# A change to a kernel

A Trainium2 kernel in raw Bass. Each change is traced through the code before it is run; then its result is given, and at the end why.

## The inputs

From the reference program:

~~~python
kernel_name = 'mk_decoder_postln_d1_seqx_r4_b80d73'
~~~

The reference program's inputs, by name, type and shape:

~~~text
x: float32 [2, 1024, 256]
ctx_1024: float32 [2, 64, 256]
mask_BxS2_ik0: int32 [2, 64]
L0_attn_qkv_w: float32 [768, 256]
L0_attn_qkv_b: float32 [768]
L0_attn_out_w: float32 [256, 256]
L0_attn_out_b: float32 [256]
L0_xattn_Wq: float32 [256, 256]
L0_xattn_Wk: float32 [256, 256]
L0_xattn_Wv: float32 [256, 256]
L0_xattn_Wo: float32 [256, 256]
L0_ffn_router_w: float32 [256, 16]
L0_ffn_router_b: float32 [16]
L0_ffn_w1: float32 [16, 256, 512]
L0_ffn_b1: float32 [16, 512]
L0_ffn_w2: float32 [16, 512, 256]
L0_ffn_b2: float32 [16, 256]
~~~

## The kernel

This version passes the check below. Parts that the changes do not touch are left out, as marked.

~~~python
from contextlib import ExitStack
import concourse.bass as bass
from concourse import mybir
from concourse.alu_op_type import AluOpType as ALU
F32 = mybir.dt.float32
F32R = mybir.dt.float32r
I32 = mybir.dt.int32
U32 = mybir.dt.uint32
ACT = mybir.ActivationFunctionType
AX = mybir.AxisListType
ds = bass.ds
P = 128
B, S, D = 2, 1024, 256
KD = D // P
NT = B * S // P
# ... lines 16 to 23 left out
E, K, I = 16, 4, 512
KI = I // P
CAP = B * S
SLOT = 256
RW = D + 2 * E
YW = D + E
YP = P + E
HOME = D + E
TOKENS = B * S
LEAST = (TOKENS * K) // SLOT
PAIRS_LEAST = LEAST // 2
PAIRS_MOST = (LEAST + E) // 2
NSTEP = 2 * PAIRS_MOST
EPS = 1e-5
NEG = -10000.0
HIDDEN = NEG * 4.0
POOL_SETUP = 30
TABLE_STEPS = 36
LOWEST, TAKEN = -3.0e38, -2.0e38
PAD = 8 - K
KEEP_OK, BV_OK, AL_OK, WVO_OK, VO_OK, TURNED_OK, KT_OK, SETUP_DVE = 2, 4, 5, 6, 8, 15, 17, 20
RAMP = 4
UNROLLED = 8
BIAS = 2
# ... lines 48 to 54 stand in the diff
    return 1 - k if isinstance(k, int) and k < 2 else k
def is_causal(t):
    return isinstance(t, int) and B <= t < 2 * B
def freed(t):
    return t + 1
def upto(t, ahead):
    return min(t + ahead, NT - 1) if isinstance(t, int) else t + ahead
def query_bank(t):
    return 6 if isinstance(t, int) and t < 2 else 4
def score_bank(t, p):
    return 4 if isinstance(t, int) and t == 0 else 2 * p
def at(fn, t, *more):
    return fn(t, t % 2, t // 2, *more)
def pipeline(eng, n, stages, ramp=None, ramp_steps=0, ending=None, unrolled=0, written=0, drain=True):
    depth = max(skew for skew, _ in stages)
    first = max(depth + depth % 2 + 2, unrolled)
    pairs = (n - first - written) // 2
    def static(t):
        for skew, fn in ramp if t < ramp_steps else ending if ending and t > n else stages:
            if 0 <= t - skew < n:
                fn(t - skew, (t - skew) % 2, (t - skew) // 2)
    for t in range(first):
        static(t)
    if pairs > 0:
        with eng.Fori(first // 2, first // 2 + pairs) as i:
            for q in range(2):
                for skew, fn in stages:
                    par = (q - skew) % 2
                    half = (q - skew - par) // 2
                    fn(i * 2 + (q - skew), par, i + half)
    for t in range(first + 2 * max(pairs, 0), n + depth if drain else n + 1):
        static(t)
def pipeline_upto(eng, more, stages, closing={}, begin=EARLY_STEPS):
    depth = max(skew for skew, _ in stages)
    first = EARLY_STEPS + depth + depth % 2 + 2
    for t in range(first):
        for skew, fn in stages:
            if t - skew >= begin:
                fn(t - skew, (t - skew) % 2, (t - skew) // 2)
    with eng.Fori(first // 2, PAIRS_MOST) as i:
        with eng.If(i < more + PAIRS_LEAST):
            for q in range(2):
                for skew, fn in stages:
                    par = (q - skew) % 2
                    fn(i * 2 + (q - skew), par, i + (q - skew - par) // 2)
    for q in range(depth):
        for skew, fn in stages:
            if q < skew:
                par = (q - skew) % 2
                closing.get((fn, skew - q), fn)(more * 2 + (2 * PAIRS_LEAST + q - skew), par, more + (PAIRS_LEAST + (q - skew - par) // 2))
def decoder_layer(nc, x, ctx, mask, qkv_w, qkv_b, out_w, out_b, wq, wk, wv, wo,
# ... lines 106 to 112 left out
    with ExitStack() as stack:
# ... lines 114 to 122 left out
        ps = stack.enter_context(nc.psum_tensor("ps", [P, 8, 512], F32))
# ... lines 124 to 150 left out
        column = sb("column", [P, P])
# ... lines 152 to 155 left out
        early = ExitStack()
        def sbe(name, shape, dt=F32):
            return sb(name, shape, dt, early)
# ... lines 159 to 227 left out
        early.close()
# ... lines 229 to 253 left out
        home_on = sbl("home_on", [P, 2, 2, E + 1])
        home_row = sbl("home_row", [P, 2, 2], U32)
# ... lines 256 to 269 left out
        chosen = sbl("chosen", [P, 2, NT, P], F32R)
        away = sbl("away", [P, 2, NT])
# ... lines 272 to 288 left out
        passed = sem("passed")
# ... lines 290 to 296 left out
        t1 = count("t1"); x1c = count("x1c")
# ... lines 298 to 308 left out
        tb = sem("tb"); tb_ps = sem("tb_ps"); tb_dve = sem("tb_dve"); b1_ok = sem("b1_ok")
# ... lines 310 to 313 left out
        hh = count("hh"); hl = count("hl"); yps = count("yps"); yok = count("yok")
        st_y = [[sem(f"st_y{p}{c}") for c in range(2)] for p in range(2)]
        hh_part = sem("hh_part"); hl_part = sem("hl_part"); yok_part = sem("yok_part")
        hm = count("hm"); hmon = count("hmon"); hmrow = count("hmrow")
        yhh = sem("yhh"); yll = sem("yll"); odd_ok = sem("odd_ok"); sh_in = sem("sh_in"); sh_pe = sem("sh_pe"); sh_act = sem("sh_act"); ld_sum = sem("ld_sum")
        pair_in = [sem(f"pair_in{m}") for m in range(NT // 2)]
        odd_in = [sem(f"odd_in{m}") for m in range(NT // 4)]
        pe_sum = sem("pe_sum"); ebns = sem("ebns"); ebna = sem("ebna"); evar = sem("evar"); erst = sem("erst"); shift_ok = sem("shift_ok"); eb = sem("eb"); eo = sem("eo")
# ... lines 322 to 332 left out
        def store_tiles(q, half, src, a, size):
            q.dma_start(half[a * P:(a + size) * P, :].rearrange("(a p) d -> p a d", p=P), src[:, a:a + size, 0:D]).then_inc(ld_sum, 16)
# ... lines 335 to 337 left out
        def _(sp):
# ... lines 339 to 349 left out
            sp.dma_start(rb[:], router_b.rearrange("(o e) -> o e", o=1).broadcast_to([P, E])).then_inc(ld_r, 16)
            for kc in range(KD):
                sp.dma_start(rw[:, kc], router_w[kc * P:(kc + 1) * P, :]).then_inc(ld_r, 16)
            for s in names:
                sp.sem_inc(s, BIAS)
            for s in (w1h, w1l, w2h, w2l, gtl, hh, hl, hmon):
                sp.sem_inc(s, EARLY_STEPS)
# ... lines 357 to 359 left out
            with sp.Fori(0, E * CAP // (4 * SLOT)) as i:
                sp.dma_start(xg_dram[ds(i * (4 * SLOT), 4 * SLOT), :].rearrange("(g p c) d -> p g c d", g=4, p=P),
                             zeros[:].unsqueeze(1).broadcast_to([P, 4, SLOT // P, RW])).then_inc(ld_zero, 16)
# ... lines 363 to 428 left out
            more = sp.value_load(more_pairs[0:1, 0:1], min_val=0, max_val=PAIRS_MOST - PAIRS_LEAST)
            pipeline_upto(sp, more, [(0, load_step), (1, load_down_step)])
            def load_even(m):
                sp.dma_start(total[:, 2 * m:2 * m + 2], sums[0][m * 2 * P:(m + 1) * 2 * P, :].rearrange("(a p) d -> p a d", p=P)).then_inc(pair_in[m], 16)
            for c in range(2):
                sp.wait_ge(st_y[1][c], more * 16 + 16 * (PAIRS_LEAST - 1))
            for m in range(NT // 4):
                sp.dma_start(total2[:, 4 * m:4 * m + 4], sums[1][m * 4 * P:(m + 1) * 4 * P, :].rearrange("(a p) d -> p a d", p=P)).then_inc(odd_in[m], 16)
            for c in range(2):
                sp.wait_ge(st_y[0][c], more * 16 + 16 * PAIRS_LEAST)
# ... lines 439 to 445 left out
        def _(pool):
# ... lines 447 to 477 left out
            pool.tensor_copy(column[:], column_i[:]).then_inc(c_pool, 1)
# ... lines 479 to 495 left out
            for b in range(B):
                pool.tensor_copy(hide_r[:, b], hide[:, b].unsqueeze(1).broadcast_to([P, KD * HPT, SK])).then_inc(mask_ok, 1)
            pool.wait_ge(c_dve, VO_OK)
            for t in range(NT // 2):
                pool.wait_ge(xT_ps, t + 1)
                pool.tensor_tensor(x_all[:, 2 * t:2 * t + 2, 0:D], x_all[:, 2 * t:2 * t + 2, 0:D], vo[:].unsqueeze(1).broadcast_to([P, 2, D]), ALU.add).then_inc(xres, 1)
# ... lines 502 to 507 left out
            for b in range(B):
                for hc in range(KD):
                    for r in range(2):
                        rows = slice(r * HALF, (r + 1) * HALF)
                        for kb, part in ((kb_h, kt_h), (kb_l, kt_l)):
                            kv = kv_step(pool.tensor_tensor(kb[rows, b * KD + hc], f(part[rows, hc, b * SK:(b + 1) * SK]).unsqueeze(1).broadcast_to([HALF, HPT, SK]),
                                                            blk[rows, r * HPT:(r + 1) * HPT].unsqueeze(2).broadcast_to([HALF, HPT, SK]), ALU.mult), kv)
                for a in range(2):
                    rows = slice(a * SK, (a + 1) * SK)
# ... lines 517 to 519 left out
            def root(t, p, k):
                pool.wait_ge(bna, done(t))
                pool.sem_inc(passed, 1)
# ... lines 523 to 525 left out
            pipeline(pool, NT, [(0, root)])
# ... lines 527 to 540 left out
            def ready(t):
# ... lines 542 to 544 left out
                pool.sem_inc(passed, 1)
            def dispatch(t, p, k):
                ready(t)
                for r in range(K):
                    send(t, p, k, r)
            def dispatch_half(t, p, k):
                ready(t)
                for r in range(K // 2):
                    send(t, p, k, r)
            def dispatch_other(t, p, k):
                for r in range(K // 2, K):
                    send(t, p, k, r)
            def dispatch_first(t, p, k):
                ready(t)
                send(t, p, k, 0)
            def dispatch_rest(t, p, k):
                for r in range(1, K):
                    send(t, p, k, r)
            steady = [(1, causal), (3, root2), (4, dispatch)]
            ending = [(4, dispatch_half), (3, root2), (4, dispatch_other)]
            closing = [(4, dispatch_first), (3, root2), (4, dispatch_rest)]
            pool.wait_ge(ld_zero, 16 * (E * CAP // (4 * SLOT) + 2))
            for t in range(NT + 4):
# ... lines 568 to 583 stand in the diff
                        in_=yb1[:, t, c] if early else yb[:, p, c], in_offset=None, compute_op=ALU.add).then_inc(st_y[p][c], 16)
# ... lines 585 to 593 stand in the diff
                    else:
                        pool.wait_ge(yok, done(t))
                    pool.sem_inc(passed, 1)
                    pool.indirect_dma_start(
                        out=sums[p], out_offset=bass.IndirectOffsetOnAxis(ap=home_row[:, p, c:c + 1], axis=0),
                        in_=yb[:, p, c], in_offset=None, compute_op=ALU.add).then_inc(st_y[p][c], 16)
            pool.wait_ge(tb, 1)
            more = pool.value_load(more_pairs[0:1, 0:1], min_val=0, max_val=PAIRS_MOST - PAIRS_LEAST)
            pipeline_upto(pool, more, [(3, results)], closing={(results, 2): results_halved, (results, 1): no_results}, begin=0)
            for m in range(NT // 2):
                pool.wait_ge(evar, m + 1)
                if m >= 2:
                    pool.wait_ge(eo, 2 * m - 2)
                pool.tensor_tensor(trstd[:, m % 2], tve[:, m % 2], mhalf[:].broadcast_to([P, 2]), ALU.pow).then_inc(erst, 1)
        @block.tensor
        def _(pe):
            def turn(bank, w):
                for kc in range(KD):
                    for ko in range(KD):
                        mm = pe.transpose(ps[:, bank, kc * D + ko * P:kc * D + (ko + 1) * P],
# ... lines 614 to 623 left out
            def values(t):
# ... lines 625 to 628 left out
                for a in range(2):
                    rows = slice((2 * t + a) * P, (2 * t + a + 1) * P)
# ... lines 631 to 745 left out
                    mm = pe.transpose(ps[:, 4 + kt // 4, (kt % 4) * P:(kt % 4 + 1) * P],
                                      prob[:, p, kt * P:(kt + 1) * P], ident[:])
                mm.then_inc(tp, 1)
            def attend(t, p, k):
                pe.wait_ge(ptl, done(t))
                pe.wait_ge(pth, done(t))
                pe.wait_ge(x1c, freed(t))
                b = t // TPB
                for kt in range(TPB):
                    mm = mm3(pe, ps[:, 7, 0:D], pT_h[:, kt], pT_l[:, kt],
                             v_h[:, ds(b * TPB + kt, 1), :].rearrange("p a d -> p (a d)"),
                             v_l[:, ds(b * TPB + kt, 1), :].rearrange("p a d -> p (a d)"), kt == 0, kt == TPB - 1)
                mm.then_inc(o_ps, 1)
            def turn_x1(t, p, k):
                pe.wait_ge(x1, done(t))
                pe.wait_ge(res, done(upto(t, 1)))
                for kc in range(KD):
                    mm = pe.transpose(ps[:, 7, D + kc * P:D + (kc + 1) * P], xs[:, p, kc * P:(kc + 1) * P], ident[:])
                mm.then_inc(t1, 1)
            def cquery(t, p, k):
# ... lines 766 to 771 stand in the diff
                bank = query_bank(t)
                for oc in range(KD):
                    for ic in range(KD):
                        mm = pe.matmul(ps[:, bank, oc * P:(oc + 1) * P], wqT[:, ic, oc * P:(oc + 1) * P],
                                       x1T[:, ic, ds(p * S + tile_of(k) * P, P)], start=ic == 0, stop=ic == KD - 1)
                mm.then_inc(cq_ps, 1)
            def cscores(t, p, k):
                if not (isinstance(t, int) and t < 2):
                    cscores_of(t, p, k)
            def cscores_of(t, p, k):
                if isinstance(t, int) and is_causal(t - 1):
                    pe.wait_ge(first_ok, t - B)
                else:
                    pe.wait_ge(csub, freed(t) + 1)
                for r in range(2):
                    rows = slice(r * HALF, (r + 1) * HALF)
                    pe.matmul(ps[:, r], ones_r[rows], hide_r[rows, p].rearrange("p h k -> p (h k)"), start=True, stop=False)
                pe.wait_ge(cqc, done(t))
                pe.wait_ge(cql, done(t))
                for hc in range(KD):
                    for q, kb in ((cq_h, kb_h), (cq_h, kb_l), (cq_l, kb_h)):
                        for r in range(2):
                            rows = slice(r * HALF, (r + 1) * HALF)
# ... lines 795 to 797 left out
            def cturn_p(t, p, k):
# ... lines 799 to 809 left out
            def cattend_first(t, p, k):
# ... lines 811 to 814 left out
            def cattend_rest(t, p, k):
# ... lines 816 to 819 left out
            def turn_o(t, p, k):
# ... lines 821 to 826 left out
            def turn_shares(half):
                pe.wait_ge(sh_in, half + 1)
                for a in range(2):
                    mm = pe.transpose(ps[:, 0, (half * 2 + a) * P:(half * 2 + a + 1) * P], shares[:, half, a], ident[:])
                mm.then_inc(sh_pe, 1)
            def bias_sums(half):
                pe.wait_ge(sh_act, 2)
                for a in range(2):
                    for i in range(4):
                        rows = slice(2 * E * i, 2 * E * (i + 1))
                        m = i // 2 * (NT // 4) + half * 2 + i % 2
                        mm = pe.matmul(ps[:, m, a * D:(a + 1) * D], shT[rows, half * 2 + a], b2s[rows], start=a == 0, stop=False, skip_group_check=True)
                mm.then_inc(eb, 1)
            def project(t, p, k):
                pe.wait_ge(coca, done(t))
                if isinstance(t, int) and t == 0:
                    pe.wait_ge(x1c, done(NT - 1))
# ... lines 844 to 852 left out
            def positions(t, p, k):
                pe.wait_ge(lmk, done(t))
                pe.wait_ge(lcar, freed(t) + 1)
                pe.wait_ge(coc, done(upto(t, 1)))
                pe.matmul(ps[:, 6, D:D + E], tri_r[:], mk[:, p], start=True, stop=True)
                pe.matmul(ps[:, 6, D + E:D + 2 * E], ones_r[:], mk[:, p], start=True, stop=True).then_inc(pos_ps, 1)
            def last_scores(t, p, k):
                scores(t, p, k)
                if isinstance(t, int) and t == NT - 1:
                    pe.wait_ge(kv_ok, B * (4 * KD + 4))
                    pe.wait_ge(mask_ok, 4 + B)
                    cquery_of(0, 0, 0)
            def last_turn_x1(t, p, k):
                if isinstance(t, int) and t == NT - 2:
                    cscores_of(1, 1, 0)
                if not (isinstance(t, int) and t == NT - 1):
                    turn_x1(t, p, k)
                if isinstance(t, int) and t == NT - 3:
                    cquery_of(1, 1, 0)
                    cscores_of(0, 0, 0)
# ... lines 873 to 880 stand in the diff
                    pe.wait_ge(b1_gel, 1)
                else:
                    pe.wait_ge(gth, done(t - 1))
                for c in range(2):
                    for kc in range(KD):
                        mm = pe.transpose(ps[:, 4, kc * SLOT + c * P:kc * SLOT + (c + 1) * P],
                                          xg[:, p, c, kc * P:(kc + 1) * P], ident[:])
                mm.then_inc(gt, 1)
            def up_early(t, p, k, half):
                if half == 0:
                    pe.wait_ge(gth, done(t))
                    pe.wait_ge(f_w1[p], 16 * k + 16)
                    if t == 0:
                        pe.wait_ge(csub, done(NT - 1))
                    elif t == 1:
                        pe.wait_ge(cpc, done(NT - 1))
                    else:
                        pe.wait_ge(gel, done(t - 2))
                for j in range(half * KI // 2, (half + 1) * KI // 2):
                    for kc in range(KD):
                        mm = pe.matmul(ps[:, 2 * p + half, (j % 2) * SLOT:(j % 2 + 1) * SLOT], w1f[:, p, kc, j * P:(j + 1) * P], gT1[:, p, kc],
                                       start=kc == 0, stop=kc == KD - 1)
                if half == 1:
                    mm.then_inc(hps, 1)
            def down_early(t, p, k, c):
                if c == 0:
# ... lines 907 to 910 left out
                    else:
                        pe.wait_ge(yok, done(t - 1))
# ... lines 913 to 922 left out
            def turn_table():
                pe.wait_ge(tb_dve, TABLE_STEPS)
# ... lines 925 to 935 left out
            at(cturn_p, NT - 1)
            at(turn_early, 0)
            at(turn_o, NT - 2)
            at(up_early, 0, 0)
            at(positions, NT - 3)
            at(project, NT - 2)
            at(cattend_first, NT - 1)
            at(turn_early, 1)
            at(cattend_rest, NT - 1)
            at(up_early, 0, 1)
            at(turn_o, NT - 1)
            at(up_early, 1, 0)
            at(positions, NT - 2)
            at(project, NT - 1)
# ... lines 950 to 952 left out
            at(positions, NT - 1)
# ... lines 954 to 980 left out
            def up(t, p, k):
# ... lines 982 to 987 left out
                if isinstance(t, int) and t == EARLY_STEPS + 1:
                    pe.wait_ge(gth, done(EARLY_STEPS - 1))
                    pe.wait_ge(yok, done(EARLY_STEPS - 1))
# ... lines 991 to 996 left out
            def down(t, p, k):
                pe.wait_ge(hl, done(t))
                pe.wait_ge(hh, done(t))
                pe.wait_ge(w2l, done(t))
                pe.wait_ge(yok, freed(t))
                for c in range(2):
                    for j in range(KI):
                        mm = mm3(pe, ps[:, 6 + p, c * D:(c + 1) * D], h_h[:, p, j, c * P:(c + 1) * P],
                                 h_l[:, p, j, c * P:(c + 1) * P], w2_h[:, p, j], w2_l[:, p, j], j == 0, j == KI - 1)
                mm.then_inc(yps, 1)
            def down_halved(t, p, k):
                for half in range(2):
                    turn_shares(half)
                pe.wait_ge(w2l, done(t))
                pe.wait_ge(yok, freed(t))
                for c in range(2):
                    for j in range(KI):
                        pe.wait_ge(hl_part, 1 + j // (KI // 2))
                        mm = mm3(pe, ps[:, 6 + p, c * D:(c + 1) * D], h_h[:, p, j, c * P:(c + 1) * P],
                                 h_l[:, p, j, c * P:(c + 1) * P], w2_h[:, p, j], w2_l[:, p, j], j == 0, j == KI - 1)
                mm.then_inc(yps, 1)
# ... lines 1018 to 1042 stand in the diff
                for dst, base in ((bq, 0), (bv, 2 * D)):
                    act.dma_start(dst[:, kc:kc + 1], qkv_b[base + kc * P:base + (kc + 1) * P].rearrange("(p o) -> p o", o=1)).then_inc(ld_c, 16)
            act.dma_start(bo[:], out_b.rearrange("(o d) -> o d", o=1).broadcast_to([P, D])).then_inc(ld_c, 16)
            act.dma_start(mask_i[:].rearrange("p b k -> p (b k)"),
                          mask.rearrange("b k -> (b k)").rearrange("(o n) -> o n", o=1).broadcast_to([P, B * SK])).then_inc(ld_c, 16)
            def x_high(t):
                act.wait_ge(xT_ps, t + 1)
                act.activation(xT_h[:, :, t * 2 * P:(t + 1) * 2 * P], ps[:, t % 2].rearrange("p (k c) -> p k c", k=KD), ACT.Copy).then_inc(xTh, 1)
            def v_high(t):
                act.wait_ge(v_ps, t + 1)
                act.activation(v_h[:, 2 * t:2 * t + 2].rearrange("p a d -> p (a d)"), ps[:, 2 + t % 2], ACT.Copy).then_inc(vh, 1)
            x_high(0)
            act.wait_ge(c_mm, 1)
            act.activation(a_h[:].rearrange("p k c -> p (k c)"), ps[:, 6], ACT.Copy).then_inc(c_act, 1)
            x_high(1)
            act.wait_ge(c_mm, 2)
            act.activation(wvo_h[:].rearrange("p k c -> p (k c)"), ps[:, 7], ACT.Copy).then_inc(c_act, 1)
            def q_high(t, p, k):
                if not p and not (isinstance(t, int) and t == 0):
                    q_high_of(t, p, k)
            def q_high_of(t, p, k):
# ... lines 1064 to 1094 left out
            def x1_turned(t, p, k):
                act.wait_ge(t1, done(t))
                act.activation(x1T[:, :, ds(t * P, P)], ps[:, 7, D:2 * D].rearrange("p (k c) -> p k c", c=P),
                               ACT.Copy).then_inc(x1c, 1)
            def q_out(t, p, k):
# ... lines 1100 to 1107 left out
            def p_out(t, p, k):
# ... lines 1109 to 1113 left out
            def o_out(t, p, k):
# ... lines 1115 to 1118 left out
            def cexps(t, p, k):
# ... lines 1120 to 1124 left out
            def x1_again(t, p, k):
                act.wait_ge(x1u, freed(t))
                act.activation(x1q[:, p], x1T[:, :, ds(p * S + tile_of(k) * P, P)], ACT.Copy).then_inc(x1a, 1)
            def neg_max(t, p, k):
                act.wait_ge(l8, done(t))
                act.activation(lmax[:, p:p + 1], mx8[:, p, PAD:PAD + 1], ACT.Copy, scale=-1.0).then_inc(lmx, 1)
            def pack_shares(half):
                act.wait_ge(lsh, done(half * (NT // 2) + NT // 2 - 1))
                for a in range(2):
                    ins = act.activation(shares[:, half, a].rearrange("p (b j e) -> p b j e", b=B, e=2 * E),
                                         x_all[:].rearrange("p (b h j a) c -> p b h j a c", b=B, h=2, a=2)[:, :, half, :, a, D:RW], ACT.Copy)
                ins.then_inc(sh_in, 1)
            def turned_shares():
                act.wait_ge(sh_pe, 2)
                act.activation(shT[:].rearrange("e g c -> e (g c)"), ps[:, 0], ACT.Copy).then_inc(sh_act, 2)
            def rexps(t, p, k):
                act.wait_ge(lmx, done(t))
                act.wait_ge(lsh, freed(t))
                act.activation(lexp[:, p], lg[:, p, 0:E], ACT.Exp, bias=lmax[:, p:p + 1]).then_inc(lex, 1)
            def top_sum(t, p, k):
                act.wait_ge(lwi, freed(t))
                act.activation(top[:, p], mx8[:, p, PAD:PAD + K], ACT.Exp, bias=lmax[:, p:p + 1], accum_out=wsum[:, p:p + 1]).then_inc(lws, 1)
            def last_exps(t, p, k):
                exps(t, p, k)
                if isinstance(t, int) and t == NT - 1:
                    q_copy(0, 0, 0)
            def last_x1_turned(t, p, k):
                if isinstance(t, int) and t == NT - 2:
                    cexps_of(0, 0, 0)
                if not (isinstance(t, int) and t == NT - 1):
                    x1_turned(t, p, k)
# ... lines 1156 to 1162 stand in the diff
                act.wait_ge(gt, done(t))
                act.wait_ge(hps, freed(t))
                act.activation(gT1[:, p].rearrange("p k c -> p (k c)"), ps[:, 4], ACT.Copy).then_inc(gth, 1)
            def gelus_early(t, p, k):
                act.wait_ge(hps, done(t))
                act.wait_ge(yps, freed(t))
                for j in range(KI):
                    ins = act.activation(hf[:, p, j], ps[:, 2 * p + j // 2, (j % 2) * SLOT:(j % 2 + 1) * SLOT],
                                         ACT.Gelu, bias=b1s1[:, j, t:t + 1])
                ins.then_inc(gel, 1)
            def y_early(t, p, k):
                expert = act.value_load(tab1[0:1, EARLY_STEPS + t:EARLY_STEPS + t + 1], min_val=0, max_val=E - 1)
                act.wait_ge(yps, done(t))
                act.wait_ge(hm, done(t))
                for c in range(2):
                    ins = act.activation(yb1[:, t, c], ps[:, 5, c * D:(c + 1) * D], ACT.Copy, scale=home1[:, t, c, ds(expert, 1)])
                ins.then_inc(yok, 1)
            act.wait_ge(tb1, 1)
            act.dma_start(b1r[:], b1).then_inc(ld_c, 16)
            act.wait_ge(b1t, 1)
            act.activation(b1s1[:].rearrange("p j t -> p (j t)"), ps[:, 4, 0:KI * EARLY_STEPS], ACT.Copy).then_inc(b1_gel, 1)
            act.wait_ge(b1_gel, 1)
            at(p_out, NT - 1)
            at(copy_early, 0)
            at(neg_max, NT - 3)
            at(rexps, NT - 3)
            at(top_sum, NT - 3)
            at(o_out, NT - 2)
            at(x1_again, NT - 1)
            at(copy_early, 1)
            at(o_out, NT - 1)
            at(neg_max, NT - 2)
            at(rexps, NT - 2)
            at(top_sum, NT - 2)
# ... lines 1197 to 1199 left out
            at(neg_max, NT - 1)
            at(rexps, NT - 1)
            at(top_sum, NT - 1)
# ... lines 1203 to 1209 left out
            for half in range(2):
                pack_shares(half)
            at(y_early, 2)
            def y_out(t, p, k):
                expert = act.value_load(tab[1:2, ds(t, 1)], min_val=0, max_val=E - 1)
                act.wait_ge(yps, done(t))
                act.wait_ge(hmon, done(t))
                if not (isinstance(t, int) and t < EARLY_STEPS + 2):
                    for c in range(2):
                        act.wait_ge(st_y[p][c], 16 * k)
                act.sem_inc(passed, 1)
                for c in range(2):
                    ins = act.activation(yb[:, p, c], ps[:, 6 + p, c * D:(c + 1) * D], ACT.Copy, scale=home_on[:, p, c, ds(expert, 1)])
                ins.then_inc(yok, 1)
            def y_out_halved(t, p, k):
                expert = act.value_load(tab[1:2, ds(t, 1)], min_val=0, max_val=E - 1)
                act.wait_ge(yps, done(t))
                act.wait_ge(hmon, done(t))
                for c in range(2):
                    act.wait_ge(st_y[p][c], 16 * k)
                act.sem_inc(passed, 1)
# ... lines 1231 to 1236 stand in the diff
                act.activation(gT_h[:, p].rearrange("p k c -> p (k c)"), ps[:, p], ACT.Copy).then_inc(gth, 1)
                if isinstance(t, int) and t == EARLY_STEPS:
                    at(y_early, EARLY_STEPS - 1)
            def w2_high(t, p, k):
                act.wait_ge(f_w2[p], 16 * k + 16)
                act.wait_ge(yps, freed(t))
                act.activation(w2_h[:, p], w2f[:, p], ACT.Copy).then_inc(w2h, 1)
            def gelus(t, p, k):
                act.wait_ge(hps, done(t))
                act.wait_ge(hl, freed(t))
                act.wait_ge(hh, freed(t))
                if isinstance(t, int) and t < EARLY_STEPS + 2:
                    act.wait_ge(yps, freed(t))
                for j in range(KI):
                    ins = act.activation(hf[:, p, j], ps[:, 2 + 2 * p + j // 2, (j % 2) * SLOT:(j % 2 + 1) * SLOT],
                                         ACT.Gelu, bias=b1s[:, j, ds(t, 1)])
                ins.then_inc(gel, 1)
            def h_high(t, p, k):
                act.wait_ge(gel, done(t))
                act.wait_ge(yps, freed(t))
                act.activation(h_h[:, p], hf[:, p], ACT.Copy).then_inc(hh, 1)
            def gelus_halved(t, p, k):
                act.wait_ge(hps, done(t))
                act.wait_ge(hl, freed(t))
                act.wait_ge(hh, freed(t))
                act.wait_ge(yps, freed(t))
                for half in range(2):
                    js = slice(half * KI // 2, (half + 1) * KI // 2)
                    for j in range(js.start, js.stop):
                        ins = act.activation(hf[:, p, j], ps[:, 2 + 2 * p + j // 2, (j % 2) * SLOT:(j % 2 + 1) * SLOT],
                                             ACT.Gelu, bias=b1s[:, j, ds(t, 1)])
                    ins.then_inc(b1_gel, 1)
# ... lines 1269 to 1275 stand in the diff
                act.wait_ge(hmon, done(t))
                for c in range(2):
                    act.activation(y_h[:, c], ps[:, 6 + p, c * D:(c + 1) * D], ACT.Copy, scale=home_on[:, p, c, ds(expert, 1)]).then_inc(yhh, 1)
            act.wait_ge(b1_ok, 1)
            act.wait_ge(tb, 1)
            more = act.value_load(more_pairs[0:1, 0:1], min_val=0, max_val=PAIRS_MOST - PAIRS_LEAST)
            pipeline_upto(act, more, [(3, y_out), (0, g_high), (1, w2_high), (1, gelus), (1, h_high)],
                          closing={(y_out, 2): y_out_halved, (y_out, 1): y_split, (gelus, 1): gelus_halved, (h_high, 1): no_high})
            for m in range(NT // 2):
                act.wait_ge(shift_ok, m + 1)
                for a in range(2):
                    act.activation(ot[:, 2 * m + a], ps[:, m, a * D:(a + 1) * D], ACT.Identity,
                                   bias=shift[:, m % 2, a:a + 1], scale=trstd[:, m % 2, a:a + 1]).then_inc(eo, 1)
        @block.vector
        def _(dve):
            n = [0]
            def step(ins):
                n[0] += 1
                ins.then_inc(c_dve, 1)
            def low(o, src, hi):
# ... lines 1296 to 1310 left out
            for kc in range(KD):
                step(dve.tensor_copy(bvr[:, kc], bv[:, kc:kc + 1].broadcast_to([P, P])))
# ... lines 1313 to 1344 left out
            for t in range(NT // 2):
# ... lines 1346 to 1363 left out
                if t == 4:
                    dve.wait_ge(c_mm, 4)
                    step(dve.tensor_tensor(kt[:].rearrange("p k (b s) -> p k b s", s=SK), ps[:, 5, 0:D].rearrange("p (k b s) -> p k b s", b=B, s=SK),
                                           keep[:].unsqueeze(1).broadcast_to([P, KD, B, SK]), ALU.mult))
# ... lines 1368 to 1384 left out
            def finish(t, p, k):
# ... lines 1386 to 1394 left out
                dve.sem_inc(passed, 1)
# ... lines 1396 to 1424 left out
            def sub_max_of(t, p, k):
                dve.wait_ge(cmx, done(t))
                dve.wait_ge(ctp, freed(t))
                dve.tensor_tensor(prob[:, p].rearrange(heads, k=SK), scored(t, p),
                                  hmax[:, p].unsqueeze(2).broadcast_to([P, HEADS, SK]), ALU.subtract).then_inc(csub, 1)
# ... lines 1430 to 1449 left out
            pipeline(dve, NT, [(3, last_finish), (2, p_low), (3, early_norm1), (1, last_max), (0, q_low)])
            pv = ps[:, 5, 0:PAIRS * 2 * VW].rearrange("p (h c) -> p h c", c=VW)
            def head_inv(t, p, k):
                dve.wait_ge(co_ps, done(t))
                dve.reciprocal(hinv[:, p].unsqueeze(2), pv[:, :, DK:VW]).then_inc(cinv, 1)
            def head_norm(t, p, k):
                dve.wait_ge(cinv, done(t))
                dve.wait_ge(cot, freed(t))
                dve.tensor_tensor(octx[:, p].rearrange("p (h d) -> p h d", d=DK), pv[:, :, 0:DK],
                                  hinv[:, p].unsqueeze(2).broadcast_to([P, HEADS, DK]), ALU.mult).then_inc(co, 1)
# ... lines 1460 to 1462 left out
            def aggr2(t, p, k):
                dve.wait_ge(cbns, done(t))
                dve.sem_inc(passed, 1)
# ... lines 1466 to 1474 left out
            def largest(t, p, k):
                dve.wait_ge(lgb, done(t))
                dve.wait_ge(lws, freed(t))
                dve.sem_inc(passed, 1)
                dve.max(mx8[:, p, PAD:PAD + 8], lg[:, p, 0:E]).then_inc(l8, 1)
            def without_top(t, p, k):
                dve.wait_ge(l8, done(t))
                dve.sem_inc(passed, 1)
# ... lines 1483 to 1495 left out
            def rows_of(t, p, k):
                dve.wait_ge(pos_ps, done(t))
                dve.wait_ge(lcar, freed(t) + 1)
                dve.tensor_tensor(taken[:, p], ps[:, 6, D:D + 2 * E].rearrange("p (a e) -> p a e", e=E),
                                  taken[:, 1 - p, 1].unsqueeze(1).broadcast_to([P, 2, E]), ALU.add).then_inc(lcar, 1)
# ... lines 1501 to 1503 left out
            def slots(t, p, k):
                dve.wait_ge(lpm, done(t))
                dve.sem_inc(passed, 1)
# ... lines 1507 to 1520 left out
            def tstep(ins):
                m[0] += 1
                ins.then_inc(tb_dve, 1)
                dve.wait_ge(tb_dve, m[0])
            def table_early(t, p, k):
                if isinstance(t, int) and t == EARLY_TILES - 1:
                    tstep(dve.scalar_tensor_tensor(cnt[:], iota16[:], -float(CAP), taken[:, p, 1], ALU.mult, ALU.add))
                    tstep(dve.scalar_tensor_tensor(cmp8[:], cnt[:].unsqueeze(2).broadcast_to([P, E, NB]), -float(SLOT - 1),
                                                   thr[:].unsqueeze(1).broadcast_to([P, E, NB]), ALU.add, ALU.is_gt))
                    tstep(dve.tensor_reduce(full[:], cmp8[:], AX.X, ALU.add))
                    tstep(dve.tensor_tensor(cmpe[:], trie[:], full[:].unsqueeze(1).broadcast_to([P, E, E]), ALU.mult))
                    tstep(dve.tensor_reduce(ends1[:], cmpe[:], AX.X, ALU.add))
                if isinstance(t, int) and t == EARLY_TILES:
                    tstep(dve.tensor_tensor(past1[:], ends1[0:1].unsqueeze(1).broadcast_to([1, EARLY_STEPS, E]),
                                            sid1[:].unsqueeze(2).broadcast_to([1, EARLY_STEPS, E]), ALU.is_le))
                    tstep(dve.tensor_reduce(es1[:], past1[:], AX.X, ALU.add))
                    tstep(dve.tensor_tensor(past1[:], past1[:], full[0:1].unsqueeze(1).broadcast_to([1, EARLY_STEPS, E]), ALU.mult))
# ... lines 1538 to 1546 left out
            def early_home(t, p, k):
                dve.wait_ge(f_x[p], 16 * k + 16)
                dve.tensor_copy(home_row1[:, t], xg[:, p, :, HOME]).then_inc(hmrow, 1)
# ... lines 1550 to 1557 left out
            pipeline(dve, NT, order + [(4, table_early)], ramp=ramp, ramp_steps=2 * B + 1, ending=ending, unrolled=UNROLLED, written=ROUNDED_OUT)
            dve.wait_ge(lcar, done(NT - 1))
            tstep(dve.scalar_tensor_tensor(cnt[:], iota16[:], -float(CAP), taken[:, (NT - 1) % 2, 1], ALU.mult, ALU.add))
            tstep(dve.tensor_tensor(cmp8[:], cnt[:].unsqueeze(2).broadcast_to([P, E, NB]),
                                    thr[:].unsqueeze(1).broadcast_to([P, E, NB]), ALU.is_gt))
            tstep(dve.tensor_reduce(ntile[:], cmp8[:], AX.X, ALU.add))
            tstep(dve.tensor_tensor(ntile[:], ntile[:], kept[:], ALU.subtract))
            tstep(dve.tensor_tensor(cmpe[:], trie[:], ntile[:].unsqueeze(1).broadcast_to([P, E, E]), ALU.mult))
# ... lines 1566 to 1570 left out
            tstep(dve.tensor_scalar(stepe[:], iota16[0:NSTEP], es[:], None, ALU.is_equal))
# ... lines 1572 to 1581 left out
            assert m[0] == TABLE_STEPS, m[0]
# ... lines 1583 to 1587 left out
            def split_w1(t, p, k):
# ... lines 1589 to 1596 left out
            def w2_low(t, p, k):
# ... lines 1598 to 1600 left out
            def home_in(t, p, k):
                dve.wait_ge(f_x[p], 16 * k + 16)
                dve.wait_ge(hmon, freed(t))
                dve.tensor_copy(home[:, p], xg[:, p, :, D:HOME + 1]).then_inc(hm, 1)
            def home_further(t, p, k):
                dve.wait_ge(hm, done(t))
                dve.wait_ge(hmrow, freed(t))
                dve.wait_ge(yok, freed(t))
                dve.tensor_copy(home_on[:, p], home[:, p]).then_inc(hmon, 1)
            def g_low(t, p, k):
                dve.wait_ge(gth, done(t))
                dve.wait_ge(hps, freed(t))
                dve.tensor_tensor(gT_l[:, p].rearrange(flat), ps[:, p], f(gT_h[:, p].rearrange(flat)), ALU.subtract).then_inc(gtl, 1)
            def h_low(t, p, k):
                dve.wait_ge(hh, done(t))
                dve.wait_ge(yps, freed(t))
                dve.tensor_tensor(h_l[:, p], hf[:, p], f(h_h[:, p]), ALU.subtract).then_inc(hl, 1)
            def h_low_halved(t, p, k):
                dve.wait_ge(yps, freed(t))
                for half in range(2):
# ... lines 1621 to 1656 stand in the diff
                dve.wait_ge(pe_sum, m + 1)
                for a in range(2):
                    dve.bn_stats(tbn[:, m % 2, a], ps[:, m, a * D:(a + 1) * D]).then_inc(ebns, 1)
                dve.wait_ge(ebns, 2 * m + 2)
                if m >= 2:
                    dve.wait_ge(shift_ok, m - 1)
                for a in range(2):
                    dve.bn_aggr(tmv[:, m % 2, a], tbn[:, m % 2, a]).then_inc(ebna, 1)
                if m >= 1:
                    shifts(m - 1)
                dve.wait_ge(ebna, 2 * m + 2)
                if m >= 2:
                    dve.wait_ge(erst, m - 1)
                dve.tensor_scalar(tve[:, m % 2], tmv[:, m % 2, :, 1], EPS, None, ALU.add).then_inc(evar, 1)
            shifts(NT // 2 - 1)
_INS = ['x', 'ctx_1024', 'mask_BxS2_ik0', 'L0_attn_qkv_w', 'L0_attn_qkv_b', 'L0_attn_out_w', 'L0_attn_out_b',
        'L0_xattn_Wq', 'L0_xattn_Wk', 'L0_xattn_Wv', 'L0_xattn_Wo', 'L0_ffn_router_w', 'L0_ffn_router_b',
        'L0_ffn_w1', 'L0_ffn_b1', 'L0_ffn_w2', 'L0_ffn_b2']
def kernel(**inputs):
    import numpy as np
# ... lines 1677 to 1688 left out
~~~

## The check

Each version is built for the chip and then run in the instruction-level simulator with its race detector on. The run must end, and the outputs must be finite and agree with the reference within bounds. A version can fail by a data race, a semaphore race, a deadlock, NaN or inf, wrong values, a read of memory that it has not written, or a refusal by the build. The simulator fills memory that was never written with NaN and refuses most reads of bytes that still belong to an earlier tile.

## Change 1, to the kernel above

~~~diff
--- before.py
+++ after.py
@@ -48,7 +48,6 @@
 EARLY_STEPS = 4
 EARLY_TILES = 10
 ROUNDED_OUT = 4
-AHEAD = 5
 def done(t):
     return t + 1 + BIAS
 def tile_of(k):
@@ -568,16 +567,22 @@
                 for skew, fn in steady if t <= NT else ending if t == NT + 1 else closing:
                     if 0 <= t - skew < NT:
                         fn(t - skew, (t - skew) % 2, (t - skew) // 2)
+            def home_rows(t, p, k):
+                pool.wait_ge(hmon, done(t))
+                pool.sem_inc(passed, 1)
+                pool.tensor_copy(home_row[:, p], home_on[:, p, :, E]).then_inc(hmrow, 1)
             def results(t, p, k):
-                pool.wait_ge(yok, done(t))
-                pool.wait_ge(hmrow, done(t))
+                early = isinstance(t, int) and t < EARLY_STEPS
                 if isinstance(t, int) and t == 0:
                     pool.wait_ge(ld_sum, 16 * (TPB + TOKENS // SLOT + 1))
                 elif not (isinstance(t, int) and t < 2):
                     for c in range(2):
                         pool.wait_ge(st_y[p][c], 16 * k)
+                if not early:
+                    home_rows(t, p, k)
+                pool.wait_ge(hmrow, done(t))
+                pool.wait_ge(yok, done(t))
                 pool.sem_inc(passed, 1)
-                early = isinstance(t, int) and t < EARLY_STEPS
                 for c in range(2):
                     pool.indirect_dma_start(
                         out=sums[p], out_offset=bass.IndirectOffsetOnAxis(ap=home_row1[:, t, c:c + 1] if early else home_row[:, p, c:c + 1], axis=0),
@@ -585,9 +590,10 @@
             def no_results(t, p, k):
                 pass
             def results_halved(t, p, k):
-                pool.wait_ge(hmrow, done(t))
                 for c in range(2):
                     pool.wait_ge(st_y[p][c], 16 * k)
+                home_rows(t, p, k)
+                pool.wait_ge(hmrow, done(t))
                 for c in range(2):
                     if c == 0:
                         pool.wait_ge(yok_part, 1)
@@ -766,6 +772,7 @@
                 if not (isinstance(t, int) and t < 2):
                     cquery_of(t, p, k)
                 if isinstance(t, int) and t == 2:
+                    pe.wait_ge(x1c, done(NT - 2))
                     turn_x1(NT - 1, (NT - 1) % 2, (NT - 1) // 2)
             def cquery_of(t, p, k):
                 pe.wait_ge(cql, freed(t) + 1)
@@ -873,8 +880,8 @@
             pipeline(pe, NT, [(2, turn_p), (4, last_turn_x1), (1, last_scores), (0, query), (2, attend)],
                      ramp=[(1, scores), (2, turn_p), (4, last_turn_x1), (0, query), (2, attend)], ramp_steps=3)
             pe.wait_ge(ld_b2, 16 * 4)
-            pipeline(pe, NT, [(1, cscores), (3, turn_o), (2, cturn_p), (4, positions), (3, project), (2, cattend_first),
-                              (0, cquery), (2, cattend_rest)], unrolled=UNROLLED, drain=False)
+            pipeline(pe, NT, [(1, cscores), (3, turn_o), (2, cturn_p), (4, positions), (3, project), (0, cquery),
+                              (2, cattend_first), (2, cattend_rest)], unrolled=UNROLLED, drain=False)
             def turn_early(t, p, k):
                 pe.wait_ge(f_x[p], 16 * k + 16)
                 if t == 0:
@@ -1018,25 +1025,24 @@
             more = pe.value_load(more_pairs[0:1, 0:1], min_val=0, max_val=PAIRS_MOST - PAIRS_LEAST)
             pipeline_upto(pe, more, [(0, turn_g), (1, up), (2, down)], closing={(down, 1): down_halved})
             def add_chosen(m):
-                pe.wait_ge(odd_ok, m + 1)
+                pe.wait_ge(tb_dve, TABLE_STEPS + 4 + m // (NT // 4) * 2)
                 for a in range(2):
                     for c in range(2):
                         for y in (y_h, y_l):
-                            pe.matmul(ps[:, m, a * D:(a + 1) * D], chosen[:, c, 2 * m + a], y[:, c], start=False, stop=False, skip_group_check=True)
+                            mm = pe.matmul(ps[:, m, a * D:(a + 1) * D], chosen[:, c, 2 * m + a], y[:, c], start=False, stop=False, skip_group_check=True)
+                mm.then_inc(eb, 1)
             def add_even(m):
+                pe.wait_ge(odd_ok, m + 1)
                 pe.wait_ge(pair_in[m], 32)
                 pe.matmul(ps[:, m], ident[:], total[:, 2 * m:2 * m + 2].rearrange("p a d -> p (a d)"), start=False, stop=True, skip_group_check=True).then_inc(pe_sum, 1)
             bias_sums(0)
             pe.wait_ge(yok, more * 2 + (2 * PAIRS_LEAST - 1 + BIAS))
             pe.wait_ge(yll, 2)
             bias_sums(1)
-            pe.wait_ge(tb_dve, TABLE_STEPS + 4)
-            for m in range(AHEAD):
+            for m in range(NT // 2):
                 add_chosen(m)
             for m in range(NT // 2):
                 add_even(m)
-                if m % 2 == 1 and AHEAD + m // 2 < NT // 2:
-                    add_chosen(AHEAD + m // 2)
         @block.scalar
         def _(act):
             for kc in range(KD):
@@ -1156,7 +1162,7 @@
                 if isinstance(t, int) and t == NT - 3:
                     q_copy(1, 1, 0)
             pipeline(act, NT, [(2, p_high), (4, last_x1_turned), (0, q_high), (1, last_exps)])
-            pipeline(act, NT, [(4, neg_max), (4, rexps), (4, top_sum), (3, o_out), (2, p_out), (1, cexps), (2, x1_again), (0, q_out)],
+            pipeline(act, NT, [(4, neg_max), (4, rexps), (4, top_sum), (3, o_out), (2, p_out), (0, q_out), (1, cexps), (2, x1_again)],
                      ramp=[(4, neg_max), (4, rexps), (4, top_sum), (3, o_out), (2, p_out), (0, q_out), (1, cexps), (2, x1_again)], ramp_steps=RAMP,
                      unrolled=UNROLLED, drain=False)
             def copy_early(t, p, k):
@@ -1231,6 +1237,7 @@
                 for c in range(2):
                     act.activation(yb[:, p, c], ps[:, 6 + p, c * D:(c + 1) * D], ACT.Copy,
                                    scale=home_on[:, p, c, ds(expert, 1)]).then_inc(yok_part if c == 0 else yok, 1)
+                turned_shares()
             def g_high(t, p, k):
                 act.wait_ge(gt, done(t))
                 act.wait_ge(hps, freed(t))
@@ -1269,7 +1276,7 @@
                     act.wait_ge(b1_gel, half + 2)
                     act.activation(h_h[:, p, js], hf[:, p, js], ACT.Copy).then_inc(hh_part, 1)
             def no_high(t, p, k):
-                turned_shares()
+                pass
             def y_split(t, p, k):
                 expert = act.value_load(tab[1:2, ds(t, 1)], min_val=0, max_val=E - 1)
                 act.wait_ge(yps, done(t))
@@ -1621,36 +1628,36 @@
                     js = slice(half * KI // 2, (half + 1) * KI // 2)
                     dve.wait_ge(hh_part, half + 1)
                     dve.tensor_tensor(h_l[:, p, js], hf[:, p, js], f(h_h[:, p, js]), ALU.subtract).then_inc(hl_part, 1)
-            def home_rows(t, p, k):
-                dve.wait_ge(hmon, done(t))
-                if not (isinstance(t, int) and t < EARLY_STEPS + 2):
-                    for c in range(2):
-                        dve.wait_ge(st_y[p][c], 16 * k)
-                dve.tensor_copy(home_row[:, p], home_on[:, p, :, E]).then_inc(hmrow, 1)
+            def no_choice(t, p, k):
+                pass
             def choose(t, p, k):
                 dve.wait_ge(hmon, done(t))
                 for c in range(2):
                     dve.tensor_scalar(away[:, c], tile0[:], -1.0, home_on[:, p, c, E:E + 1], ALU.mult, ALU.add).then_inc(tb_dve, 1)
                 dve.wait_ge(tb_dve, TABLE_STEPS + 2)
-                for c in range(2):
-                    dve.tensor_tensor(chosen[:, c], column[:].unsqueeze(1).broadcast_to([P, NT, P]),
-                                      away[:, c].unsqueeze(2).broadcast_to([P, NT, P]), ALU.is_equal).then_inc(tb_dve, 1)
+                choose_half(0)
                 expert = dve.value_load(tab[1:2, ds(t, 1)], min_val=0, max_val=E - 1)
                 dve.wait_ge(yhh, 2)
                 for c in range(2):
                     dve.scalar_tensor_tensor(y_l[:, c], ps[:, 6 + p, c * D:(c + 1) * D], home_on[:, p, c, ds(expert, 1)], f(y_h[:, c]),
                                              ALU.mult, ALU.subtract).then_inc(yll, 1)
+                choose_half(1)
+            def choose_half(half):
+                tiles = slice(half * NT // 2, (half + 1) * NT // 2)
+                for c in range(2):
+                    dve.tensor_tensor(chosen[:, c, tiles], column[:].unsqueeze(1).broadcast_to([P, NT // 2, P]),
+                                      away[:, c, tiles].unsqueeze(2).broadcast_to([P, NT // 2, P]), ALU.is_equal).then_inc(tb_dve, 1)
             dve.wait_ge(tb, 1)
             at(split_up, EARLY_STEPS)
             more = dve.value_load(more_pairs[0:1, 0:1], min_val=0, max_val=PAIRS_MOST - PAIRS_LEAST)
-            pipeline_upto(dve, more, [(0, split_w1), (3, home_rows), (2, home_further), (0, home_in), (0, g_low), (1, w2_low), (1, h_low)], closing={(h_low, 1): h_low_halved, (home_rows, 1): choose})
+            pipeline_upto(dve, more, [(0, split_w1), (3, no_choice), (2, home_further), (0, home_in), (0, g_low), (1, w2_low), (1, h_low)], closing={(h_low, 1): h_low_halved, (no_choice, 1): choose})
             def shifts(m):
                 dve.wait_ge(erst, m + 1)
                 if m >= 2:
                     dve.wait_ge(eo, 2 * m - 2)
                 dve.scalar_tensor_tensor(shift[:, m % 2], tmv[:, m % 2, :, 0], -1.0, trstd[:, m % 2], ALU.mult, ALU.mult).then_inc(shift_ok, 1)
             for m in range(NT // 2):
-                dve.wait_ge(eb, 1 + m // 2 % 2)
+                dve.wait_ge(eb, 3 + m)
                 dve.wait_ge(odd_in[m // 2], 16)
                 dve.tensor_tensor(ps[:, m], ps[:, m], total2[:, 2 * m:2 * m + 2].rearrange("p a d -> p (a d)"), ALU.add).then_inc(odd_ok, 1)
             for m in range(NT // 2):
~~~

### Trace

1. Hunks in order.
 - `AHEAD` goes.
 - Pool gains `home_rows`. It reads `home_on`, writes `home_row`, waits `hmon` and increments `hmrow`. `results` and `results_halved` call it.
 - PE `cquery(2)` gains a wait on `x1c` before `turn_x1(NT - 1)` (bank 7).
 - PE's second pipeline moves `cquery` ahead of `cattend_first`.
 - `add_chosen` now waits `tb_dve` and increments `eb`; `add_even` waits `odd_ok`. All eight chosen adds come first.
 - ACT's steady order puts `q_out` before `cexps`. `turned_shares` moves from `no_high` to the end of `y_out_halved`.
 - DVE loses `home_rows`, splits the write of `chosen` in two halves, and waits `eb` at `3 + m`.

2. Is any use of `AHEAD` left? Its uses were `range(AHEAD)` and the refill branch in the PE tail, both removed. No printed line uses it.

3. `home_row` on Pool: does the copy overwrite offsets that a DMA still reads? For t=4 (p=0, k=2), the DMAs of t=0 and t=2 bring `st_y[0][c]` to 32, and `pool.wait_ge(st_y[p][c], 16 * k)` waits 32 before `home_rows`. For t=6, k=3: 48 includes t=4, the first user of slot 0. In the loop t is not an int, so the wait is always there, and `results_halved` has it too. The reader follows `pool.wait_ge(hmrow, done(t))`, so the eight cores' copy has completed. The Trainium skill asks for such a wait when a Pool instruction reads partitions that a different core wrote in the preceding Pool instruction; here it exists.

4. `home_on`, read by Pool and written by DVE. `home_rows` waits `hmon >= t+3`. `hmon` starts at BIAS plus EARLY_STEPS = 6, and `home_further(4)` makes 7 = done(4). The overwrite in `home_further(6)` waits `hmrow >= freed(6) = 7`. Two from BIAS, four from `early_home` and one from Pool's t=4 make 7, so the old reader is done. The operands are SBUF, [P,2] fp32 to [P,2] uint32. Pool's limit is PSUM, which is not touched.

5. Can increments of `hmrow` from two engines meet the same wait? DVE gives values 3 to 6. Pool gives 7 onward, only after `results(3)` has passed `wait_ge(hmrow, done(3))`, which is 6 and needs all four early increments. The increments are ordered, so no wait is ambiguous.

6. Does the new DVE-to-Pool-to-DVE path make a cycle? `home_further(t)` needs `hmrow` of t-2. Pool gives it once `results(t-3)` has passed `yok` of t-3 and `st_y` of t-4 is complete. `home_further(t)` already waits `yok, freed(t)`, that is `yok` of t-2, later than t-3. The trip at t=6: Pool needs `yok(3)`, from `y_early(3)` in `g_high(4)`, which needs `gt(4)` and older work, none of it behind `home_further(6)`. Near the end, with n steps, `home_further(n-1)` needs `hmrow(n-3)`, made in Pool's q=0 by `results(n-3)`. `y_out_halved(n-2)` needs `hmon(n-2)`, issued in DVE's q=0. No loop closes.

7. DVE's pipeline depth: `(3, no_choice)` keeps depth 3. In the closing, q=2 gives `(no_choice, 1)` and hence `choose` at n-1, as before. Tile n-1 has no Pool use: `(results, 1)` is `no_results`, and `choose` reads `home_on` after `hmon`.

8. `turn_x1(15)` on bank 7, columns D:2D. Before it came behind `cattend_first(0)`; now it runs earlier. Could it overwrite turn 14 before ACT reads it? The added `pe.wait_ge(x1c, done(NT - 2))` is 17: BIAS 2 plus fifteen `x1_turned` calls, 0 to 14. ACT's first pipeline issues `x1_turned(14)` in its drain, so the value arrives. The unchanged waits on `x1` and `res` cover the input and the other half of bank 7. `co_ps` could not have been given earlier than this in the old order either, because `cattend_rest` followed `cquery`.

9. `cquery(t)` earlier: bank 4 for t>=2. At t=2 the earlier users are `turn_p` results, and `attend(15)` waited `ptl` and `pth` for them. At t=9, `wait_ge(cql, freed(t) + 1)` is 11 = done(8), the reader of the previous query. `cattend_first` is left out; the DVE view `pv` places its result in bank 5, not 4.

10. ACT's order with `q_out(t)` before `cexps(t-1)`: does `q_out(9)` depend on `cexps(8)`? `cquery(9)` on PE comes after `cturn_p(7)`, `project(6)` and `positions(5)`, all of older tiles, whose exps were issued in earlier ACT steps. `cexps(8)` is next consumed by `cturn_p(8)` in PE step 10. The new steady order equals the ramp order. The DVE order list is left out, so a cycle through it cannot be excluded fully, though no printed wait makes one.

11. `turned_shares` moved: ACT closing runs gelus at q=0, `y_out_halved(n-2)` at q=1, then `turned_shares`. PE gives `sh_pe` in `down_halved`, right after `down(n-2)`, waiting only on `sh_in`. `y_out_halved` needs `yps(n-2)`, which PE has issued before. Bank 0 is read by ACT while PE writes bank 7. `bias_sums(0)` overwrites bank 0 only after `sh_act >= 2`. That closes both the hang and the collision.

12. `chosen` halves: `away` makes `tb_dve` TABLE_STEPS+2, `choose_half(0)` +4 and `choose_half(1)` +6. PE waits +4 for m=0..3, which read tiles 0..7, exactly `slice(0, 8)`. For m=4..7 it waits +6 and reads tiles 8..15. `y_h` and `y_l` are covered by `pe.wait_ge(yll, 2)`, since DVE waited `yhh` first. Broadcast shapes are [P, 8, P] on both inputs and the output. `choose_half` is defined before `choose` is called.

13. Tail counts. `bias_sums` give `eb` 1 and 2, and `add_chosen(m)` gives 3+m. DVE at m=0 waits 3, at m=3 waits 6, at m=7 waits 10: the very increment after bank m's chosen adds. PE touches bank m again only in `add_even(m)` behind `odd_ok >= m+1`. While DVE is in bank 0, PE may be in banks 1 to 7 only. DVE's loop starts after `choose_half(1)`, which waits for nothing of PE's tail, so no hang.

14. Accumulation bits: `bias_sums` starts with `start=a == 0` per bank, and the a=1 columns find clear bits and overwrite. Chosen adds then accumulate with the bits set. DVE's add neither sets nor clears bits, and `add_even` accumulates onto it. Each term, bias, last step, odd and even, enters once. Banks 6 and 7 are released by `yok(n-2)` and `yll` before `bias_sums(1)`.

15. Weighing: no fault is found. The riskiest new access is Pool's write of `home_row` in slot p, closed by `pool.wait_ge(st_y[p][c], 16 * k)` ahead of it, and for bank m by `dve.wait_ge(eb, 3 + m)`. The remaining risk is in the unprinted DVE order. The forecast is a pass.

Verdict before the run: it passes the check (chance of passing: 83 in 100).

### Result

The version passed the check.

## Why change 1 passed

A near version failed with a data race:

~~~text
PsumBankConflict: PSUM bank conflict (core 0): PE WRITE(ps) and the earlier Activation READ(ps) both use PSUM bank 7, partitions 0-31, and nothing orders them: the earlier instruction is Activation instruction #93 and engine PE is only synchronized with Activation instructions through #92.
Prior Instruction I-4024 : ACT Activation wait:S[t1]>=17 out=[dt.float32@x1T_set+1792:[[4096, 128], [2048, 2], [1, 128]]] in=[dt.float32@ps_set+3840:[[4096, 128], [1, 256]], 0, 1, 0] func=ActivationFunctionType.Copy  update:S[x1c]++1
[cut]
~~~

From that version to this one:

~~~diff
--- before.py
+++ after.py
@@ -773,4 +773,5 @@
                     cquery_of(t, p, k)
                 if isinstance(t, int) and t == 2:
+                    pe.wait_ge(x1c, done(NT - 2))
                     turn_x1(NT - 1, (NT - 1) % 2, (NT - 1) // 2)
             def cquery_of(t, p, k):
~~~

The tightest spot is bank 7 around `turn_x1(NT - 1, ...)` inside `cquery`. The change moves `(0, cquery)` ahead of `(2, cattend_first)`, so at PE step 2 this transpose issues before `cattend_first(0)`. ACT's `x1_turned(14)` may still be reading the same columns. The line that holds is `pe.wait_ge(x1c, done(NT - 2))`: done(14) is 17, which is BIAS 2 plus the fifteen increments of tiles 0 to 14.

The near version differs only in lacking that line. Its message names an Activation read that waits `S[t1]>=17`, writes x1T at 1792 = 14 × 128 and reads ps at 3840 = 7 × 512 + 256. That is `x1_turned(14)`. The PE write is not named; it is likely `turn_x1(15)`, at `ps[:, 7, D + kc * P:...]`. PE was ordered only through #92, while the reader is #93. In `last_x1_turned`, `cexps_of(0, 0, 0)` stands just before `x1_turned(14)`, so that likely fits #92.

In the earlier kernel `cattend_first(0)` stood in front, and its left-out waits likely covered #93. The rule comes from the message and the PSUM page: TensorE and ScalarE may not share a bank and quadrant unordered.

On a chip. No chip run of this version is shown, and a pass in the simulator leaves that open.

The trace in hindsight. The forecast was right. Step 8 decided it: it saw that `turn_x1(15)` had moved ahead of `cattend_first(0)` and closed the bank 7 read of tile 14 with the count 17. Recounting gives the same values: `hmrow` 7 for `home_further(6)`, `cql` 11 at tile 9, `eb` 3 to 10, and `tb_dve` +4 then +6. Step 9 on `cattend_first`, step 10 on the DVE order and the `co_ps` remark in step 8 rested on left-out lines. The pass settles step 10's open doubt about a cycle for the simulated run.

To carry over. When a stage on one engine is moved ahead of another, check which waits of the overtaken stage had been ordering its PSUM writes after another engine's reads of the same bank, and whether an explicit wait with the right count replaces them.
